# A change to a kernel

A Trainium2 kernel in raw Bass. Each change is traced through the code before it is run; then its result is given, and at the end why.

## The inputs

From the reference program:

~~~python
kernel_name = 'mk_macaron_d1_jaxref_r8_55cd96'
~~~

The reference program's inputs, by name, type and shape:

~~~text
L0_attn_x: float32 [8, 512, 128]
L0_attn_w_qkv: float32 [3072, 128]
L0_attn_w_fproj: float32 [64, 32]
L0_attn_b_fproj: float32 [64]
L0_attn_w_out: float32 [128, 1024]
L0_attn_b_out: float32 [128]
L0_ffn_gate_w: float32 [8, 128]
L0_ffn_we_gate: float32 [8, 128, 128]
L0_ffn_we_up: float32 [8, 128, 128]
L0_ffn_we_down: float32 [8, 128, 128]
L0_ffn_ws_gate: float32 [256, 128]
L0_ffn_ws_up: float32 [256, 128]
L0_ffn_ws_down: float32 [128, 256]
~~~

## The kernel

This version passes the check below. Parts that the changes do not touch are left out, as marked.

~~~python
from contextlib import ExitStack
import concourse.bass as bass
from concourse import mybir
F32 = mybir.dt.float32
F32R = mybir.dt.float32r
BF16 = mybir.dt.bfloat16
I32 = mybir.dt.int32
ALU = mybir.AluOpType
ACT = mybir.ActivationFunctionType
AX = mybir.AxisListType
P = 128
B, T, D = 8, 512, 128
TT = T // P
HEADS, DH = 16, 64
INNER = HEADS * DH
PAIRS = HEADS // 2
# ... lines 17 to 19 left out
CAPACITY = -(-5 * B * T * TOPK // (4 * E))
# ... lines 21 to 23 left out
PARTS = 4
# ... lines 25 to 34 left out
class Steps:
    def __init__(self, eng, sem, base=0):
        self.eng, self.sem, self.base, self.n = eng, sem, base, 0
    def mark(self, ins):
        ins.then_inc(self.sem, 1)
        self.n += 1
    def wait(self):
        self.eng.wait_ge(self.sem, self.base + self.n)
# ... lines 43 to 45 left out
def macaron(nc, x, w_gate_up, w_down, gate_t, w_qk, w_v, w_out, b_out, fproj, bproj,
            rope, fourier, consts, consts_b, sel, out):
    with ExitStack() as ctx:
        def sb(name, shape, dt=F32):
            return ctx.enter_context(nc.sbuf_tensor(name, shape, dt))
        def sem(name):
            return ctx.enter_context(nc.semaphore(name))
        x_tok = sb("x_tok", [P, B, TT, D])
# ... lines 54 to 60 left out
        qk_hi = sb("qk_hi", [P, PAIRS, PARTS, P], F32R)
        qk_lo = sb("qk_lo", [P, PAIRS, PARTS, P], F32R)
        v_hi = sb("v_hi", [P, INNER], F32R)
        v_lo = sb("v_lo", [P, INNER], F32R)
        wo = sb("wo", [P, PAIRS, D])
        bo = sb("bo", [P, 1])
        rope_t = sb("rope_t", [P, 2, T])
        fenc = sb("fenc", [P, 2, T])
# ... lines 69 to 74 left out
        x_hi = sb("x_hi", [P, T], F32R)
        x_lo = sb("x_lo", [P, T], F32R)
# ... lines 77 to 81 left out
        ve = sb("ve", [P, TT])
        rs = sb("rs", [P, TT])
        rsi = sb("rsi", [P, TT], I32)
        nt = sb("nt", [P, 3, TT])
        work = sb("work", [P, 3 * 4096])
        v_all = work[:, 0:4096].rearrange("p (t n) -> p t n", t=TT)
        pt = work[:, 4096:].rearrange("p (g h k q) -> p g h k q", g=2, h=2, k=TT)
        st_qk = work[:, 0:PAIRS * PARTS * P].rearrange("p (a b n) -> p a b n", a=PAIRS, b=PARTS)
        st_v = work[:, 4096:4096 + INNER]
        st_gu = work[:, 4096 + INNER:4096 + INNER + 2 * GROUPS * P]
        prob = sb("prob", [P, NP, T])
        act_g, prod = prob[:, 0:2, :], prob[:, 2:4, :]
        comb_t = sb("comb_t", [P, T], BF16)
        route = sb("route", [P, 8, TT, E])
        pair_gt = sb("pair_gt", [P, TT, E, E])
        pair_ge = sb("pair_ge", [P, TT, E, E])
        small = sb("small", [P, 8, TT])
        mask_b = sb("mask_b", [P, TT, E], BF16)
        count_b = sb("count_b", [P, E], BF16)
        count = sb("count", [P, E])
        tile_n = sb("tile_n", [P, E])
        comb3 = sb("comb3", [P, TT, SPLIT3, E], BF16)
        o_t = sb("o_t", [P, 2, T])
        q_st = sb("q_st", [P, 2, 2, T], F32R)
        k_hh = sb("k_hh", [P, 2, 2, T], F32R)
        k_ll = sb("k_ll", [P, 2, 2, T], F32R)
        hid_hi, hid_lo = k_hh[:, 0], k_ll[:, 0]
        rope_tmp = sb("rope_tmp", [P, PARTS, T])
        neg_max = sb("neg_max", [P, 2, UNITS])
        den = sb("den", [P, 2, UNITS])
        rec = sb("rec", [P, 3, UNITS])
        rec3 = sb("rec3", [P, 2, SPLIT3, 2, TT], BF16)
        rec_all = sb("rec_all", [P, T])
        st_down = work[:, 4096 + INNER + 2 * GROUPS * P:4096 + INNER + 3 * GROUPS * P]
        free = 4096 + INNER + 3 * GROUPS * P
        fourier_s, fproj_s = work[0:NF, free:free + T], work[0:NF, free + T:free + T + P]
        bproj_s = sb("bproj_s", [P, 1])
        bank = [ctx.enter_context(nc.psum_tensor(f"bank{i}", [P, T], F32)) for i in range(8)]
        in_x, in_ffn, in_att, in_small = sem("in_x"), sem("in_ffn"), sem("in_att"), sem("in_small")
# ... lines 121 to 126 stand in the diff
        q_split = sem("q_split")
        k_own_low = sem("k_own_low")
        k_far_high = sem("k_far_high")
        x_moved = sem("x_moved")
        block = ctx.enter_context(nc.Block())
        progs = {e: [] for e in ("sync", "scalar", "vector", "tensor", "gpsimd")}
        def setup_sync(sp):
            sp.dma_start(x_tok[:, 0], x[0].rearrange("(t p) d -> p t d", p=P)).then_inc(in_x0, 16)
            sp.dma_start(ident[:], consts[0]).then_inc(in_first, 16)
            sp.dma_start(gate_w[:], gate_t).then_inc(in_first, 16)
            sp.dma_start(st_gu, w_gate_up).then_inc(in_ffn, 16)
            sp.dma_start(fourier_s, fourier).then_inc(in_fourier, 16)
            sp.dma_start(fproj_s, fproj).then_inc(in_fourier, 16)
            sp.dma_start(bproj_s[:], bproj).then_inc(in_fourier, 16)
            sp.dma_start(lower[:].rearrange("p a b -> p (a b)"), consts[1][:, 0:E * E]).then_inc(in_small, 16)
            sp.dma_start(st_down, w_down).then_inc(in_ffn, 16)
            sp.dma_start(before_b[:], consts_b[0]).then_inc(in_small, 16)
            sp.dma_start(ident_b[:], consts_b[1]).then_inc(in_small, 16)
            sp.dma_start(sel_b[:].rearrange("p e m -> p (e m)"), sel).then_inc(in_small, 16)
            for b in range(1, B):
                sp.dma_start(x_tok[:, b], x[b].rearrange("(t p) d -> p t d", p=P)).then_inc(in_x, 16)
            sp.dma_start(work[:, 0:PAIRS * PARTS * P], w_qk).then_inc(in_att, 16)
            sp.dma_start(st_v, w_v).then_inc(in_att, 16)
            sp.dma_start(wo[:].rearrange("p g d -> p (g d)"), w_out).then_inc(in_att, 16)
            sp.dma_start(rope_t[:].rearrange("p a t -> p (a t)"), rope).then_inc(in_att, 16)
            sp.dma_start(bo[:], b_out).then_inc(in_att, 16)
        def setup_act(act):
            act.wait_ge(in_first, 32)
            nc.scalar.activation(gate_hi[:], gate_w[:], ACT.Copy).then_inc(w_hi_ready, 1)
            act.wait_ge(in_fourier, 48)
            act.wait_ge(fenc_ps, 1)
            nc.scalar.activation(fenc[:, 1, :], bank[6][:], ACT.Identity, bias=bproj_s[:, 0:1]).then_inc(fenc_ready, 1)
            act.wait_ge(fenc_ready, 1)
            nc.scalar.activation(fenc[:, 0, :], fenc[:, 1, :], ACT.Copy, scale=QSCALE).then_inc(fenc_ready, 1)
        def ffn_weights_high(act):
            act.wait_ge(in_ffn, 32)
            nc.scalar.activation(gu_hi[:].rearrange("p g n -> p (g n)"), st_gu, ACT.Copy).then_inc(w_hi_ready, 1)
            nc.scalar.activation(down_hi[:].rearrange("p g n -> p (g n)"), st_down, ACT.Copy).then_inc(w_hi_ready, 1)
        def setup_dve(dve):
            nc.vector.memset(ones_b[:], 1.0).then_inc(consts_ready, 1)
            nc.vector.memset(comb_t[:], 0.0).then_inc(consts_ready, 1)
        def gate_low(dve):
            dve.wait_ge(w_hi_ready, 1)
            nc.vector.tensor_tensor(gate_lo[:], gate_w[:], gate_hi[:], ALU.subtract).then_inc(w_lo_ready, 1)
        def gate_up_low(dve):
            dve.wait_ge(w_hi_ready, 2)
            nc.vector.tensor_tensor(gu_lo[:].rearrange("p g n -> p (g n)"), st_gu,
                                    gu_hi[:].rearrange("p g n -> p (g n)"), ALU.subtract).then_inc(w_lo_ready, 1)
        def down_low(dve):
            dve.wait_ge(w_hi_ready, 3)
            nc.vector.tensor_tensor(down_lo[:].rearrange("p g n -> p (g n)"), st_down,
                                    down_hi[:].rearrange("p g n -> p (g n)"), ALU.subtract).then_inc(w_lo_ready, 1)
# ... lines 179 to 181 left out
        def norm_stage(steps, n, xb):
# ... lines 183 to 187 left out
            elif n == 1:
                steps.mark(nc.vector.tensor_tensor(mv[:, :, 0], even[:, :, 1], odd[:, :, 1], ALU.add))
                steps.mark(nc.vector.tensor_tensor(mv[:, :, 1], even[:, :, 1], odd[:, :, 1], ALU.subtract))
# ... lines 191 to 193 left out
                steps.mark(nc.vector.tensor_scalar(rs[:], ve[:], 1.0 / D, EPS, ALU.mult, ALU.add))
                steps.mark(nc.vector.tensor_tensor(nt[:, 0, :], mv[:, :, 1], mv[:, :, 1], ALU.mult))
            elif n == 3:
                steps.mark(nc.vector.scalar_tensor_tensor(ve[:], nt[:, 0, :], 0.25, rs[:], ALU.mult, ALU.add))
            elif n == 4:
                steps.mark(nc.vector.tensor_scalar(rsi[:], ve[:].bitcast(I32), 1, None, ALU.logical_shift_right))
            elif n == 5:
                steps.mark(nc.vector.tensor_scalar(rs[:].bitcast(I32), rsi[:], -1, RSQRT_MAGIC, ALU.mult, ALU.add))
            elif n < LN_STAGES - 1:
                if n % 3 == 0:
                    steps.mark(nc.vector.tensor_tensor(nt[:, 0, :], ve[:], rs[:], ALU.mult))
                    steps.mark(nc.vector.tensor_scalar(nt[:, 2, :], rs[:], -0.5, None, ALU.mult))
                elif n % 3 == 1:
                    steps.mark(nc.vector.tensor_tensor(nt[:, 1, :], nt[:, 0, :], rs[:], ALU.mult))
                else:
                    steps.mark(nc.vector.scalar_tensor_tensor(rs[:], nt[:, 1, :], -3.0, nt[:, 2, :],
                                                              ALU.add, ALU.mult))
            else:
                for t in range(TT):
                    last = nc.vector.tensor_scalar(xn[:, t, :], xb(t), mean[:, t:t + 1], rs[:, t:t + 1],
                                                   ALU.subtract, ALU.mult)
                    if t < TT - 1:
                        steps.mark(last)
                return last
        def layer_norm(steps, xb):
            for n in range(LN_STAGES):
                last = norm_stage(steps, n, xb)
            return last
        def ffn(tag, last, follow=None):
            s = {n: sem(f"{tag}_{n}") for n in (
                "xn_ready", "xt_ps", "x_hi_ready", "x_lo_ready", "logits_t", "logits_copied", "logits",
                "shifted", "exps", "masks", "pos", "comb_parts", "comb_ps", "comb_ready", "gate_ps", "up_ps", "silu",
                "gated", "weight_ps", "hidden", "hid_hi_ready", "hid_lo_ready", "y_ps", "y_copied",
                "yt_ps", "x_done")}
            G, U, C = (bank[0], bank[1]), (bank[2], bank[3]), (bank[4], bank[5])
            Y, M = bank[6], bank[7]
            YT = C[1]
            M_log = M[:, 0:TT * E]
            M_comb = M[0:SPLIT3 * E, 0:T // 2].bitcast(BF16)
# ... lines 233 to 239 stand in the diff
            NORM_AT = {0: range(11, 13), 1: range(13, 15), 2: range(15, 16)}
            NORM_FIRST_AT = {0: range(0, 4), 1: range(4, 10), 2: range(10, 16)}
            ROUTE_EARLY_AT = {6: range(0, 2), 7: range(2, 5), 8: range(5, 6), 9: range(6, 8)}
            ROUTE_AT = {0: range(8, 14), 1: range(14, 20)}
            FRONT_AT, GATE_AT, LOGITS_AT, EXP_AT, POSITIONS_AT, COMBINE_AT = 4, 6, 6, 7, 2, 3
            def groups(eng, step, end, first=0):
                for k in range(first, OPEN):
                    step(0, k, False, True)
                with eng.Fori(0, B - 1) as b:
                    for k in range(OPEN, GROUPS):
                        step(b, k, True, True)
                    for k in range(OPEN):
                        step(b + 1, k, True, True)
                for k in range(OPEN, GROUPS):
                    step(B - 1, k, True, False)
                end(B)
            def group(b, k):
                return b * GROUPS + k
            def behind(b, k, lag):
                return (b, k - lag) if k >= lag else (b - 1, k - lag + GROUPS)
            def of_batch(ap, b):
                return ap[:, bass.ds(b & 1, 1), :].rearrange("p a t -> p (a t)")
            def places(early):
                if early:
                    return bank[6], lambda b: x_hi[:], lambda b: x_lo[:]
                return bank[7], lambda b: of_batch(x2_hi, b), lambda b: of_batch(x2_lo, b)
            def pe(pe, early=False):
                M, xh, xl = places(early)
                def front(b):
                    pe.wait_ge(s["xn_ready"], b + 1)
                    for t in range(TT):
                        ins = nc.tensor.transpose(M[:, t * P:(t + 1) * P], xn[:, t, :], ident[:])
                    ins.then_inc(s["xt_ps"], 1)
                def gate(b):
                    pe.wait_ge(s["x_hi_ready"], b + 1)
                    pe.wait_ge(s["x_lo_ready"], b + 1)
                    for n, (w, x_part) in enumerate(((gate_hi, xh), (gate_hi, xl), (gate_lo, xh))):
                        ins = nc.tensor.matmul(M[0:E, :], w[:], x_part(b), start=(n == 0), stop=(n == 2))
                    ins.then_inc(s["logits_t"], 1)
                def turn_logits(b):
                    pe.wait_ge(s["logits_copied"], b + 1)
                    for t in range(TT):
                        ins = nc.tensor.transpose(M[:, t * P:(t + 1) * P], log_t[:, t * P:(t + 1) * P], ident[:])
# ... lines 283 to 296 left out
                def positions(b):
                    if last and isinstance(b, int) and b == 0:
                        pe.wait_ge(att["x_done"], B)
# ... lines 300 to 325 left out
                def project(b, k, before):
                    pe.wait_ge(s["hid_lo_ready"], group(b, k + 1))
                    if k == 0 and before:
                        pe.wait_ge(s["y_copied"], b)
                    for n, (w, a) in enumerate(((down_hi, hid_hi), (down_lo, hid_hi), (down_hi, hid_lo))):
                        ins = nc.tensor.matmul(Y[:], w[:, k, :], a[:, k % 2, :], start=(k == 0 and n == 0),
                                               stop=(k == GROUPS - 1 and n == 2))
                    ins.then_inc(s["y_ps"], 1)
                def transpose_y(b):
                    pe.wait_ge(s["y_copied"], b)
                    pe.wait_ge(s["hidden"], b * E)
                    for t in range(TT):
                        ins = nc.tensor.transpose(YT[:, t * P:(t + 1) * P], y_f[:, t * P:(t + 1) * P], ident[:])
                    ins.then_inc(s["yt_ps"], 1)
                def between(b, k, before, more):
# ... lines 341 to 348 left out
                    if before or k >= LAG_Y:
                        project(*behind(b, k, LAG_Y), before)
                def step(b, k, before, more):
                    gate_up(b, k, before, more)
                    if k == LAG_Y - 1 and not before:
                        pe.wait_ge(w_lo_ready, 3)
# ... lines 355 to 365 left out
                def end(b):
                    weights(b - 1, GROUPS - 2)
                    weights(b - 1, GROUPS - 1)
                    for k in range(LAG_Y):
                        project(*behind(b, k, LAG_Y), True)
# ... lines 371 to 373 left out
                if tag == "f1":
                    pe.wait_ge(in_first, 32)
                    front(0)
                    pe.wait_ge(w_lo_ready, 1)
# ... lines 378 to 381 left out
                    pe.wait_ge(w_lo_ready, 2)
                    pe.wait_ge(fenc_ready, 1)
                groups(pe, step, end, 0 if tag == "f1" else EARLY_GROUPS)
            def act(act, early=False):
                M, xh, xl = places(early)
                def x_high(b):
                    act.wait_ge(s["xt_ps"], b + 1)
                    nc.scalar.activation(xh(b), M[:], ACT.Copy).then_inc(s["x_hi_ready"], 1)
                def copy_logits(b):
                    act.wait_ge(s["logits_t"], b + 1)
                    nc.scalar.activation(log_t, M[:], ACT.Copy).then_inc(s["logits_copied"], 1)
# ... lines 393 to 400 left out
                def hidden_high(b, k, before):
# ... lines 402 to 407 left out
                    nc.scalar.activation(hid_hi[:, k % 2, :], hid[:, k % NH, :], ACT.Copy)\
                      .then_inc(s["hid_hi_ready"], 1)
                def copy_y(b):
                    act.wait_ge(s["y_ps"], b * GROUPS)
                    nc.scalar.activation(y_f, Y[:], ACT.Copy, scale=0.5).then_inc(s["y_copied"], 1)
# ... lines 413 to 440 left out
                if tag == "f2":
                    act.wait_ge(q_split, B * PAIRS)
                    act.wait_ge(k_own_low, B * PAIRS)
                    act.wait_ge(k_far_high, B * PAIRS)
                groups(act, step, end)
            def dve(dve, early=False):
# ... lines 447 to 451 left out
                def x_low(b):
                    dve.wait_ge(s["x_hi_ready"], b + 1)
                    nc.vector.tensor_tensor(xl(b), M[:], xh(b),
                                            ALU.subtract).then_inc(s["x_lo_ready"], 1)
                def route_stage(n, b):
# ... lines 457 to 461 left out
                    elif n == 1:
                        tt(big(0), logits, per_e(small_t(0)), ALU.subtract).then_inc(s["shifted"], 1)
# ... lines 464 to 505 left out
                    elif n == 17:
                        routed.mark(tt(big(7), big(6), comb3[:, :, 0, :], ALU.subtract))
                    elif n == 18:
                        routed.mark(nc.vector.tensor_copy(comb3[:, :, 1, :], big(7)))
                    else:
                        tt(comb3[:, :, 2, :], big(7), comb3[:, :, 1, :], ALU.subtract).then_inc(s["comb_parts"], 1)
# ... lines 512 to 536 left out
                def residual(b):
                    dve.wait_ge(s["yt_ps"], b)
                    xb = x_tok[:, bass.ds(b - 1, 1), :, :].rearrange("p a t d -> p (a t d)")
                    nc.vector.tensor_tensor(xb, YT[:], xb, ALU.add).then_inc(s["x_done"], 1)
                    dve.wait_ge(s["x_done"], b)
                def norm_and_route(norms, b_norm, routes, b_route):
                    for n in range(max(len(norms), len(routes))):
                        if n < len(routes):
                            route_stage(routes[n], b_route)
                        if n < len(norms):
                            ins = norm_stage(steps, norms[n], x_tile(b_norm & (B - 1)))
                            if ins is not None:
                                ins.then_inc(s["xn_ready"], 1)
                def step(b, k, before, more):
# ... lines 551 to 557 left out
                    if k == 0 and not before and tag == "f1":
                        down_low(dve)
                        dve.wait_ge(in_x, 16 * (B - 1))
# ... lines 561 to 581 left out
                if tag == "f1":
# ... lines 583 to 590 left out
                    dve.wait_ge(w_lo_ready, 2)
# ... lines 592 to 599 left out
                with dve.Fori(0, B - 1) as b:
# ... lines 601 to 607 left out
                for k in range(OPEN, GROUPS):
                    step(B - 1, k, True, False)
                end(B)
            def pool(pool):
                def hidden_low(b, k, before):
# ... lines 613 to 615 left out
                    nc.gpsimd.tensor_tensor(hid_lo[:, k % 2, :], hid[:, k % NH, :], hid_hi[:, k % 2, :],
                                            ALU.subtract).then_inc(s["hid_lo_ready"], 1)
                for k in range(2):
                    hidden_low(0, k, False)
                with pool.Fori(0, B - 1) as b:
# ... lines 621 to 624 left out
                for k in range(2, GROUPS):
                    hidden_low(B - 1, k, True)
            def sync(sp):
                if last:
                    with sp.Fori(0, B) as b:
                        sp.wait_ge(s["x_done"], b + 1)
                        sp.dma_start(out[bass.ds(b, 1)].rearrange("a (t p) d -> p (a t) d", p=P),
                                     x_tok[:, bass.ds(b, 1)].rearrange("p a t d -> p (a t) d")).then_inc(stored, 16)
                    sp.wait_ge(stored, 16 * B)
            early_steps = []
            def early_norm(dve, n):
                if n == 0:
                    early_steps.append(Steps(dve, step_sem))
                ins = norm_stage(early_steps[0], n, lambda t: x_tok[:, 0, t, :])
                if ins is not None:
                    ins.then_inc(s["xn_ready"], 1)
            return dict(tensor=pe, scalar=act, vector=dve, gpsimd=pool, sync=sync, early_norm=early_norm, x_done=s["x_done"],
                        xn_ready=s["xn_ready"])
        def attention():
            s = {n: sem(f"att_{n}") for n in (
                "xn_ready", "xt_ps", "x_hi_ready", "x_lo_ready", "qk_ps", "roped", "added", "own_high",
                "v_ps", "v_ready", "scores", "maxes", "probs", "pt_ps", "pt_ready", "o_ps",
                "rec_ready", "rec_t_ps", "rec_t_ready", "rec_ps", "rec_copied", "o_ready",
                "y_ps", "y_copied", "yt_ps", "x_done")}
            S, PT = (bank[0], bank[1]), (bank[2], bank[3])
            O, R, J, Y = bank[4], bank[5], bank[6], bank[7]
            R_t = R[0:SPLIT3 * UNITS, 0:P // 2].bitcast(BF16)
            y_end = rope_tmp[:, 0, :]
            rec_t = comb_t[:, 0:P]
            step_sem, pool_step = dve_step["att"], sem("pool_step")
            ORDER = (2, 3, 0, 1)
            OWN = (slice(0, DH), slice(DH, P))
            FAR = (slice(DH, P), slice(0, DH))
            PARTS_AT = {0: (0,), 1: (1,), 2: (2, 3)}
            PART_BANK = (J, R, J, R)
            V_BANK = (Y, O, PT[0], PT[1])
            PV_AT = {3: 0, 4: 1, 5: 2, 7: 3}
            V_AT = (3, 4, 5, 6)
            V_PAIR = {PAIRS - 1: 0, 2: 1}
            OPEN = 3
            FRONT_PAIR, FRONT_UNIT = PAIRS - 2, 4
            NORM_AT = [(j, u) for j in range(OPEN, FRONT_PAIR) for u in (1, 3, 5, 6, 7)] + [(FRONT_PAIR, 1)]
            REC_STEPS = 5
            nothing = lambda b, j: None
# ... lines 669 to 675 stand in the diff
                    pe.wait_ge(w_lo_ready, 4)
                    pe.wait_ge(s["x_lo_ready"], 1)
                    if i:
                        pe.wait_ge(s["roped"], i)
                    for n, (w, a) in enumerate(((qk_hi, x_hi), (qk_lo, x_hi), (qk_hi, x_lo))):
                        ins = nc.tensor.matmul(Y[:], w[:, 0, ORDER[i], :], a[:], start=(n == 0), stop=(n == 2))
                    ins.then_inc(s["qk_ps"], 1)
                if k == EARLY_FRONT:
                    pe.wait_ge(ffn1["xn_ready"], B + 1)
                    for t in range(TT):
                        ins = nc.tensor.transpose(Y[:, t * P:(t + 1) * P], xn[:, t, :], ident[:])
                    ins.then_inc(s["xt_ps"], 1)
            def qk_high(act, b):
                act.wait_ge(in_att, 16 * 5)
                pair = bass.ds(b, 1)
                nc.scalar.activation(qk_hi[:, pair, 2:4], st_qk[:, pair, 2:4], ACT.Copy)
                nc.scalar.activation(qk_hi[:, pair, 0:2], st_qk[:, pair, 0:2], ACT.Copy,
                                     scale=QSCALE).then_inc(w_hi_ready, 1)
            def qk_low(dve, b):
                dve.wait_ge(w_hi_ready, b + 4)
                pair = bass.ds(b, 1)
                nc.vector.tensor_tensor(qk_lo[:, pair, 2:4], st_qk[:, pair, 2:4], qk_hi[:, pair, 2:4], ALU.subtract)
# ... lines 698 to 715 stand in the diff
                if k in EARLY_PARTS:
                    i = EARLY_PARTS[k]
# ... lines 718 to 723 stand in the diff
                with eng.Fori(0, B - 1) as b:
                    for j in range(OPEN, PAIRS):
                        pair(b, j, 2, True)
                    for j in range(OPEN):
                        pair(b + 1, j, 2, True)
                for j in range(OPEN, PAIRS):
                    pair(B - 1, j, 2, False)
                end(B - 1)
            def unit_of(b, j, u):
                return b * (PAIRS * UNITS) + (j * UNITS + u)
            def pe(pe):
                def front(b):
                    pe.wait_ge(s["xn_ready"], b)
                    for t in range(TT):
                        ins = nc.tensor.transpose(J[:, t * P:(t + 1) * P], xn[:, t, :], ident[:])
                    ins.then_inc(s["xt_ps"], 1)
                def roped(b, j, i):
                    pe.wait_ge(s["roped"], b * (PAIRS * PARTS) + (j * PARTS + i + 1))
                def project(b, j, i):
                    if i >= 2:
                        roped(b, j, i - 2)
                    for n, (w, a) in enumerate(((qk_hi, x_hi), (qk_lo, x_hi), (qk_hi, x_lo))):
                        ins = nc.tensor.matmul(PART_BANK[i][:], w[:, j % PAIRS, ORDER[i], :], a[:],
                                               start=(n == 0), stop=(n == 2))
                    ins.then_inc(s["qk_ps"], 1)
                def values(b, half, t, to=J):
                    if t and to is J:
                        pe.wait_ge(s["v_ready"], b * (2 * TT) + (half * TT + t))
                    cols = slice(half * T, (half + 1) * T)
                    tok = slice(t * P, (t + 1) * P)
                    for n, (a, w) in enumerate(((x_hi, v_hi), (x_lo, v_hi), (x_hi, v_lo))):
                        ins = nc.tensor.matmul(to[:], a[:, tok], w[:, cols], start=(n == 0), stop=(n == 2))
                    ins.then_inc(s["v_ps"], 1)
                def scores(b, j, u, first):
                    h, qt = divmod(u, TT)
                    if u == 0:
                        pe.wait_ge(q_split, b * PAIRS + (j + 1))
                        pe.wait_ge(k_own_low, b * PAIRS + (j + 1))
                        pe.wait_ge(k_far_high, b * PAIRS + (j + 1))
# ... lines 763 to 791 left out
                def reciprocals(b, j):
                    pe.wait_ge(s["rec_t_ready"], b * PAIRS + (j + 1))
                    for qt in range(TT):
                        for h in range(2):
                            ins = nc.tensor.matmul(R[h * DH:(h + 1) * DH, qt * P:(qt + 1) * P],
                                                   sel_b[:, h * TT + qt, 0:DH], rec_t, start=True, stop=True)
                    ins.then_inc(s["rec_ps"], 1)
                def project_out(b, j):
                    pe.wait_ge(s["o_ready"], b * PAIRS + (j + 1))
                    j = j % PAIRS
                    nc.tensor.matmul(Y[:], wo[:, j, :], o_t[:, j % 2, :], start=(j == 0),
# ... lines 803 to 809 left out
                def pair(b, j, before, more):
                    nxt = more or j < PAIRS - 1
                    batch_before = not (isinstance(b, int) and b == 0)
                    for u in range(UNITS):
                        scores(b, j, u, before == 0)
                        if not more and (j, u) == (FRONT_PAIR, FRONT_UNIT):
                            roped(b, j + 1, 2)
# ... lines 817 to 821 left out
                        if nxt:
# ... lines 823 to 828 left out
                            for i in PARTS_AT.get(u, ()):
                                project(b, j + 1, i)
                        if (j, u) == (FRONT_PAIR, FRONT_UNIT) and more:
                            roped(b, j + 1, 2)
                            front(b + 1)
                        if j in V_PAIR and u in V_AT and (more or j != PAIRS - 1):
                            if u == V_AT[0]:
                                roped(b, j + 1, 2)
                            values(b + 1 if j == PAIRS - 1 else b, V_PAIR[j], V_AT.index(u))
                        if u >= LAG:
                            transposes(b, j, u - LAG, before == 0)
                        elif before:
                            transposes(b, j - 1, UNITS - LAG + u)
                        if before and u in PV_AT:
                            apply_v(b, j - 1, PV_AT[u], before == 1)
                        if before and u == 5:
                            if nxt:
                                roped(b, j + 1, 3)
                            transpose_reciprocals(b, j - 1)
                        if before == 2 and u == 6:
                            if j == 2 and batch_before:
                                pe.wait_ge(s["x_done"], b)
                            project_out(b, j - 2)
                        if before and u == 6:
                            reciprocals(b, j - 1)
                        if j == 2 and u == 1 and batch_before:
                            transpose_y(b, y_t)
                def end(b):
                    j = PAIRS - 1
                    for u in range(UNITS - LAG, UNITS):
                        transposes(b, j, u)
                    pe.wait_ge(s["rec_copied"], b * PAIRS + j)
                    transpose_reciprocals(b, j)
                    project_out(b, j - 1)
                    for k in range(TT):
                        apply_v(b, j, k)
                    reciprocals(b, j)
                    pe.wait_ge(x_moved, 2)
                    ffn_early["gate_up"](0, 0, False, True)
                    project_out(b, j)
                    ffn_early["gate_up"](0, 1, False, True)
# ... lines 870 to 879 stand in the diff
            def act(act):
                def x_high(b):
                    act.wait_ge(s["xt_ps"], b + 1)
                    nc.scalar.activation(x_hi[:], J[:], ACT.Copy).then_inc(s["x_hi_ready"], 1)
                def values(b, half, t, of=J):
                    act.wait_ge(s["v_ps"], b * (2 * TT) + (half * TT + t + 1))
                    nc.scalar.activation(v_all[:, t, half * T:(half + 1) * T], of[:], ACT.Copy)\
                      .then_inc(s["v_ready"], 1)
                def exponentials(b, j, u, first):
                    act.wait_ge(s["maxes"], unit_of(b, j, u + 1))
                    if not first or u >= NP:
                        act.wait_ge(s["pt_ps"], unit_of(b, j, u + 1 - NP))
                    nc.scalar.activation(prob[:, u % NP, :], S[u % 2][:], ACT.Exp,
                                         bias=neg_max[:, j % 2, u:u + 1],
                                         accum_out=den[:, j % 2, u:u + 1]).then_inc(s["probs"], 1)
                def move(b, j, u):
                    h, qt = divmod(u, TT)
                    act.wait_ge(s["pt_ps"], unit_of(b, j, u + 1))
                    nc.scalar.activation(pt[:, j % 2, h, :, qt * P:(qt + 1) * P],
                                         PT[u % 2][:].rearrange("p (k q) -> p k q", q=P),
                                         ACT.Copy).then_inc(s["pt_ready"], 1)
                def far_high(b, j):
                    act.wait_ge(s["added"], b * (2 * PAIRS) + (2 * j + 1))
                    for h in range(2):
                        ins = nc.scalar.activation(k_hh[FAR[h], j % 2, h, :], rope_tmp[OWN[h], 2, :], ACT.Copy)
                    ins.then_inc(k_far_high, 1)
                def copy_reciprocals(b, j):
                    act.wait_ge(s["rec_t_ps"], b * PAIRS + (j + 1))
                    nc.scalar.activation(rec_t[0:SPLIT3 * UNITS, :], R_t, ACT.Copy).then_inc(s["rec_t_ready"], 1)
                def spread_reciprocals(b, j, before):
                    act.wait_ge(s["rec_ps"], b * PAIRS + (j + 1))
                    if before == 2:
                        act.wait_ge(s["o_ready"], b * PAIRS + j)
                    nc.scalar.activation(rec_all[:], R[:], ACT.Copy).then_inc(s["rec_copied"], 1)
                def copy_y(b, to):
                    act.wait_ge(s["y_ps"], b * PAIRS)
                    nc.scalar.activation(to, Y[:], ACT.Identity, bias=bo[:, 0:1]).then_inc(s["y_copied"], 1)
                ffn_early = ffn2["scalar"](act, early=True)
                def pair(b, j, before, more):
                    nxt = more or j < PAIRS - 1
                    batch_before = not (isinstance(b, int) and b == 0)
                    for u in range(UNITS):
# ... lines 922 to 924 left out
                        if not more and (j, u) == (FRONT_PAIR + 1, 1):
                            act.wait_ge(q_split, B * PAIRS)
                            act.wait_ge(k_own_low, B * PAIRS)
                            ffn_early["copy_logits"](0)
                        if not more and (j, u) == (FRONT_PAIR + 1, 4):
                            ffn_early["exponentials"](0)
                            nc.scalar.activation(q_st[:, 0, 0, :], x_hi[:], ACT.Copy).then_inc(x_moved, 1)
# ... lines 932 to 954 left out
                act.wait_ge(w_lo_ready, W_ALL)
# ... lines 956 to 959 left out
            def dve(dve):
                def x_low(b):
                    dve.wait_ge(s["x_hi_ready"], b + 1)
                    nc.vector.tensor_tensor(x_lo[:], J[:], x_hi[:], ALU.subtract).then_inc(s["x_lo_ready"], 1)
                def rope_part(b, j, i):
                    dve.wait_ge(s["qk_ps"], b * (PAIRS * PARTS) + (j * PARTS + i + 1))
                    nc.vector.tensor_tensor(rope_tmp[:, ORDER[i], :], PART_BANK[i][:], rope_t[:, ORDER[i] % 2, :],
                                            ALU.mult).then_inc(s["roped"], 1)
                def k_own_high(b, j):
                    dve.wait_ge(s["added"], b * (2 * PAIRS) + (2 * j + 1))
                    for h in range(2):
                        ins = nc.vector.tensor_copy(k_hh[OWN[h], j % 2, h, :], rope_tmp[OWN[h], 2, :])
                    ins.then_inc(s["own_high"], 1)
                def k_far_low(b, j):
                    dve.wait_ge(s["own_high"], b * PAIRS + (j + 1))
                    for h in range(2):
                        steps.mark(nc.vector.tensor_tensor(k_ll[FAR[h], j % 2, h, :], rope_tmp[OWN[h], 2, :],
                                                           k_hh[OWN[h], j % 2, h, :], ALU.subtract))
                def q_high(b, j):
                    dve.wait_ge(s["added"], b * (2 * PAIRS) + (2 * j + 2))
                    for h in range(2):
                        steps.mark(nc.vector.tensor_copy(q_st[OWN[h], j % 2, h, :], rope_tmp[OWN[h], 0, :]))
                def q_low(b, j):
                    steps.wait()
                    for h in range(2):
                        ins = nc.vector.tensor_tensor(q_st[FAR[h], j % 2, h, :], rope_tmp[OWN[h], 0, :],
                                                      q_st[OWN[h], j % 2, h, :], ALU.subtract)
# ... lines 987 to 991 left out
                def reciprocals(b, j, n):
# ... lines 993 to 999 left out
                    elif n == 2:
                        steps.mark(nc.vector.tensor_tensor(rec[:, 1, :], rec[:, 0, :], parts[0], ALU.subtract))
                    elif n == 3:
                        steps.mark(nc.vector.tensor_copy(parts[1], rec[:, 1, :]))
                    else:
                        nc.vector.tensor_tensor(parts[2], rec[:, 1, :], parts[1],
                                                ALU.subtract).then_inc(s["rec_ready"], 1)
                def normalise(b, j):
                    dve.wait_ge(s["o_ps"], b * PAIRS + (j + 1))
                    dve.wait_ge(s["rec_copied"], b * PAIRS + (j + 1))
                    nc.vector.tensor_tensor(o_t[:, j % 2, :], O[:], rec_all[:], ALU.mult).then_inc(s["o_ready"], 1)
                def residual(b):
                    dve.wait_ge(s["yt_ps"], b)
                    which = slice(b - 1, b) if isinstance(b, int) else bass.ds(b - 1, 1)
                    xb = x_tok[:, which, :, :].rearrange("p a t d -> p (a t d)")
                    nc.vector.tensor_tensor(xb, Y[:], xb, ALU.add).then_inc(s["x_done"], 1)
                    dve.wait_ge(s["x_done"], b)
                ffn_early = {}
                ROUTE_AT = {3: (0, 1), 5: (2, 3), 6: (4, 5), 7: (6, 7)}
                def pair(b, j, before, more):
                    nxt = more or j < PAIRS - 1
                    batch_before = not (isinstance(b, int) and b == 0)
                    for u in range(UNITS):
                        maxima(b, j, u)
                        if not more and (j, u) == (FRONT_PAIR, FRONT_UNIT):
                            ffn_early.update(ffn2["vector"](dve, early=True))
                            ffn_early["x_low"](0)
                        if not more and j == FRONT_PAIR + 1:
                            for n in ROUTE_AT.get(u, ()):
                                ffn_early["route_stage"](n, 0)
                        if before and 1 <= u < REC_STEPS:
                            reciprocals(b, j - 1, u)
                        if nxt:
                            for i in PARTS_AT.get(u, ()):
                                rope_part(b, j + 1, i)
                            {3: k_own_high, 4: k_far_low, 5: q_high, 6: q_low}.get(u, nothing)(b, j + 1)
                        if before == 2 and u == 0:
                            normalise(b, j - 2)
                        if before and u == 0:
                            reciprocals(b, j - 1, 0)
                        if (j, u) == (FRONT_PAIR, FRONT_UNIT) and more:
                            x_low(b + 1)
                        if j == 2 and u == 2 and batch_before:
                            residual(b)
                        if more and (j, u) in NORM_AT:
                            ins = norm_stage(steps, NORM_AT.index((j, u)), x_tile(b + 1))
                            if ins is not None:
                                ins.then_inc(s["xn_ready"], 1)
                        if not more and (j, u) in NORM_AT:
                            ffn2["early_norm"](dve, NORM_AT.index((j, u)))
                def end(b):
                    j = PAIRS - 1
                    early_routed.append(ffn_early["routed"].n)
                    nc.vector.tensor_copy(q_st[:, 1, 0, :], x_lo[:]).then_inc(x_moved, 1)
                    normalise(b, j - 1)
                    for n in range(REC_STEPS):
                        reciprocals(b, j, n)
                    normalise(b, j)
# ... lines 1058 to 1065 stand in the diff
                q_low(0, 0)
                for j in range(OPEN):
                    pair(0, j, min(j, 2), True)
                first = steps.n
                per = LN_STEPS + (REC_STEPS - 1 + 4) * PAIRS
                with dve.Fori(0, B - 1) as b:
                    steps = Steps(dve, step_sem, b * per + first)
                    for j in range(OPEN, PAIRS):
                        pair(b, j, 2, True)
                    for j in range(OPEN):
                        pair(b + 1, j, 2, True)
                    assert steps.n == per, (steps.n, per)
                steps = Steps(dve, step_sem, (B - 1) * per + first)
                for j in range(OPEN, PAIRS):
                    pair(B - 1, j, 2, False)
                end(B - 1)
            def pool(pool):
                def rotate(g, parity):
                    tmp = lambda part: rope_tmp[:, part, :]
                    steps = Steps(pool, pool_step, g * 3)
                    pool.wait_ge(s["roped"], g * PARTS + 2)
                    steps.link(nc.gpsimd.tensor_tensor(tmp(3), tmp(3), fenc[:, 1, :], ALU.add))
                    nc.gpsimd.tensor_tensor(tmp(2), tmp(2), tmp(3), ALU.add).then_inc(s["added"], 1)
                    pool.wait_ge(s["roped"], g * PARTS + PARTS)
                    steps.link(nc.gpsimd.tensor_tensor(tmp(1), tmp(1), fenc[:, 0, :], ALU.add))
                    nc.gpsimd.tensor_tensor(tmp(0), tmp(0), tmp(1), ALU.add).then_inc(s["added"], 1)
                    pool.wait_ge(s["added"], g * 2 + 2)
                    pool.wait_ge(s["own_high"], g + 1)
                    steps.link(nc.gpsimd.tensor_tensor(k_ll[OWN[0], parity, 0, :], tmp(2)[OWN[0]],
                                                       k_hh[OWN[0], parity, 0, :], ALU.subtract))
                    nc.gpsimd.tensor_tensor(k_ll[OWN[1], parity, 1, :], tmp(2)[OWN[1]],
                                            k_hh[OWN[1], parity, 1, :], ALU.subtract).then_inc(k_own_low, 1)
                    pool.wait_ge(k_own_low, g + 1)
                pool.wait_ge(fenc_ready, 2)
                with pool.Fori(0, B * PAIRS // 2) as two:
                    rotate(two * 2, 0)
                    rotate(two * 2 + 1, 1)
            return dict(tensor=pe, scalar=act, vector=dve, gpsimd=pool, x_done=s["x_done"],
                        early=dict(tensor=early_pe, scalar=early_act, vector=early_dve, fill_at=FILL_AT,
# ... lines 1105 to 1109 left out
        ffn1, ffn2 = ffn("f1", False, follow=att["early"]), ffn("f2", True)
# ... lines 1111 to 1115 left out
        def _(act):
            setup_act(act)
            ffn1["scalar"](act)
# ... lines 1119 to 1121 left out
        def _(dve):
            setup_dve(dve)
            ffn1["vector"](dve)
# ... lines 1125 to 1127 left out
        def _(pe):
            setup_pe(pe)
            ffn1["tensor"](pe)
# ... lines 1131 to 1133 left out
        def _(pool):
            ffn1["gpsimd"](pool)
            att["gpsimd"](pool)
            ffn2["gpsimd"](pool)
def kernel(L0_attn_x, L0_attn_w_qkv, L0_attn_w_fproj, L0_attn_b_fproj, L0_attn_w_out, L0_attn_b_out,
# ... lines 1139 to 1149 left out
    qk = qk.reshape(PARTS, PAIRS, P, D).transpose(3, 1, 0, 2)
# ... lines 1151 to 1154 left out
    fproj = a(L0_attn_w_fproj).T
    freqs = np.float32(10000.0) ** (-np.arange(0, DH, 2, dtype=np.float32) / np.float32(DH))
    pos = np.arange(T, dtype=np.float32)
    angles = (pos[:, None] * freqs[None, :]).astype(np.float32).astype(np.float64)
    cos = np.repeat(np.cos(angles), 2, axis=1).T
    sin = np.repeat(np.sin(angles), 2, axis=1).T * np.where(np.arange(DH) < half, -1.0, 1.0)[:, None]
# ... lines 1161 to 1168 left out
    before = np.triu(np.ones((P, P), np.float32), 1)
# ... lines 1170 to 1173 left out
    arrays = {
# ... lines 1175 to 1177 left out
        "gate_t": a(L0_ffn_gate_w).T,
        "w_qk": qk.reshape(P, -1),
        "w_v": wqkv[2].reshape(INNER, D).T,
# ... lines 1181 to 1196 left out
    out = nc.dram_tensor("out", (B, T, D), F32, kind="ExternalOutput").ap()
# ... lines 1198 to 1200 left out
~~~

## The check

Each version is built for the chip and then run in the instruction-level simulator with its race detector on. The run must end, and the outputs must be finite and agree with the reference within bounds. A version can fail by a data race, a semaphore race, a deadlock, NaN or inf, wrong values, a read of memory that it has not written, or a refusal by the build. The simulator fills memory that was never written with NaN and refuses most reads of bytes that still belong to an earlier tile.

## Change 1, to the kernel above

~~~diff
--- before.py
+++ after.py
@@ -121,6 +121,7 @@
         in_first, in_fourier, in_x0 = sem("in_first"), sem("in_fourier"), sem("in_x0")
         consts_ready = sem("consts_ready")
         w_hi_ready, w_lo_ready = sem("w_hi_ready"), sem("w_lo_ready")
+        v_hi_ready = sem("v_hi_ready")
         fenc_ps, fenc_ready = sem("fenc_ps"), sem("fenc_ready")
         dve_step = {ph: sem(f"dve_step_{ph}") for ph in ("setup", "f1", "att", "f2")}
         stored = sem("stored")
@@ -233,7 +234,7 @@
             step_sem, route_sem = dve_step[tag], sem(f"{tag}_route_step")
             x2_hi, x2_lo = q_st[:, 0], q_st[:, 1]
             hid = work[:, 4096 + INNER:4096 + INNER + NH * T].rearrange("p (n t) -> p n t", n=NH)
-            y_f, log_t = rope_tmp[:, 0, :], rope_tmp[:, 1, :]
+            y_f, log_t = o_t[:, 0, :], rope_tmp[:, 1, :]
             LAG_Y = 4
             OPEN = 4
             NORM_EARLY_AT = {5: range(0, 1), 6: range(1, 4), 7: range(4, 7), 8: range(7, 9), 9: range(9, 11)}
@@ -669,7 +670,8 @@
             W_ALL = 3 + PAIRS + 2
             FILL_AT = 5
             EARLY_FRONT = 5
-            EARLY_PARTS = {7: 0, 8: 1}
+            EARLY_PARTS = {6: 0, 7: 1, 8: 2, 9: 3}
+            EARLY_V = {4: 0, 9: 1}
             def early_pe(pe, k):
                 if k in EARLY_PARTS:
                     i = EARLY_PARTS[k]
@@ -698,18 +700,13 @@
                 nc.vector.scalar_tensor_tensor(qk_lo[:, pair, 0:2], st_qk[:, pair, 0:2], QSCALE,
                                                qk_hi[:, pair, 0:2], ALU.mult, ALU.subtract).then_inc(w_lo_ready, 1)
             def early_act(act, k):
-                if k in (FILL_AT + 1, FILL_AT + 2):
-                    cols = slice((k - FILL_AT - 1) * T, (k - FILL_AT) * T)
-                    nc.scalar.activation(v_hi[:, cols], st_v[:, cols], ACT.Copy).then_inc(w_hi_ready, 1)
+                if k in EARLY_V:
+                    cols = slice(EARLY_V[k] * T, (EARLY_V[k] + 1) * T)
+                    nc.scalar.activation(v_hi[:, cols], st_v[:, cols], ACT.Copy).then_inc(v_hi_ready, 1)
                 if k == EARLY_FRONT:
                     act.wait_ge(s["xt_ps"], 1)
                     nc.scalar.activation(x_hi[:], Y[:], ACT.Copy).then_inc(s["x_hi_ready"], 1)
             def early_dve(dve, k):
-                if k in (FILL_AT + 1, FILL_AT + 2):
-                    cols = slice((k - FILL_AT - 1) * T, (k - FILL_AT) * T)
-                    dve.wait_ge(w_hi_ready, 3 + PAIRS + k - FILL_AT)
-                    nc.vector.tensor_tensor(v_lo[:, cols], st_v[:, cols], v_hi[:, cols],
-                                            ALU.subtract).then_inc(w_lo_ready, 1)
                 if k == EARLY_FRONT:
                     dve.wait_ge(s["x_hi_ready"], 1)
                     nc.vector.tensor_tensor(x_lo[:], Y[:], x_hi[:], ALU.subtract).then_inc(s["x_lo_ready"], 1)
@@ -718,6 +715,11 @@
                     dve.wait_ge(s["qk_ps"], i + 1)
                     nc.vector.tensor_tensor(rope_tmp[:, ORDER[i], :], Y[:], rope_t[:, ORDER[i] % 2, :],
                                             ALU.mult).then_inc(s["roped"], 1)
+                if k in EARLY_V:
+                    cols = slice(EARLY_V[k] * T, (EARLY_V[k] + 1) * T)
+                    dve.wait_ge(v_hi_ready, EARLY_V[k] + 1)
+                    nc.vector.tensor_tensor(v_lo[:, cols], st_v[:, cols], v_hi[:, cols],
+                                            ALU.subtract).then_inc(w_lo_ready, 1)
             def pairs(eng, pair, end):
                 for j in range(OPEN):
                     pair(0, j, min(j, 2), True)
@@ -870,10 +872,8 @@
                     transpose_y(b + 1, y_end)
                 pe.wait_ge(w_lo_ready, W_ALL)
                 pe.wait_ge(s["x_lo_ready"], 1)
-                for i in range(len(EARLY_PARTS), PARTS):
-                    if PART_BANK[i] is R:
-                        pe.wait_ge(ffn1["x_done"], B)
-                    project(0, 0, i)
+                pe.wait_ge(ffn1["x_done"], B)
+                roped(0, 0, PARTS - 1)
                 for t in range(TT):
                     values(0, 0, t, V_BANK[t])
                 pairs(pe, pair, end)
@@ -1058,8 +1058,6 @@
                     residual(b + 1)
                 assert len(NORM_AT) == LN_STAGES
                 steps = Steps(dve, step_sem)
-                for i in range(len(EARLY_PARTS), PARTS):
-                    rope_part(0, 0, i)
                 k_own_high(0, 0)
                 k_far_low(0, 0)
                 q_high(0, 0)
~~~

### Trace

1. The diff, hunk by hunk.
 - New semaphore `v_hi_ready`.
 - `y_f` moves from `rope_tmp[:, 0, :]` to `o_t[:, 0, :]` for f1 and f2; `log_t` stays in `rope_tmp[:, 1, :]`.
 - `EARLY_PARTS` becomes {6:0, 7:1, 8:2, 9:3}; `EARLY_V = {4:0, 9:1}` is new.
 - `early_act` makes the `v_hi` halves at k=4 and k=9 and increments `v_hi_ready` instead of `w_hi_ready`.
 - `early_dve` makes the `v_lo` halves after the rope part, waiting on `v_hi_ready`, still incrementing `w_lo_ready`.
 - PE loses the late `project(0, 0, i)` loop and gains waits for `x_done` of f1 and for `roped`.
 - DVE loses the late `rope_part(0, 0, i)` loop.

2. `v_hi_ready` counts. ACT increments it once at k=4 and once at k=9. DVE waits `EARLY_V[k] + 1`, so 1 and 2. One engine increments, in order, and nothing else waits on it. The printed `w_hi_ready` waits are 1, 2, 3 and `b + 4` for b=0..7, at most 11. Remaining increments are 1 (gate) + 2 (gu, down) + 8 (`qk_high`) = 11. If the v half at k=4 of the last batch precedes the last fill at `FILL_AT = 5`, the old shared counter would have let `qk_low` of pair 7 through early. The separate semaphore removes that. Closed.

3. `w_lo_ready` counts. Setup gives 3, `qk_low` gives 8, the v halves give 2: 13, and `W_ALL = 3 + PAIRS + 2 = 13`. Does an earlier v increment satisfy a threshold in place of a weight? The intermediate waits 1, 2, 3 and 4 lie long before the last batch, where the front of batch B happens; only the full 13 remains after. All increments come from DVE. Closed.

4. Source of the v halves. ACT reads `st_v = work[:, 4096:5120]`. `qk_high` on ACT executes `act.wait_ge(in_att, 16 * 5)`, and that covers all five loads including `w_v`. In the last batch ACT has passed it for earlier pairs, so k=4 is late enough. DVE sees the load through `v_hi_ready`. `hid` begins at 4096 + INNER, so it does not touch `st_v`. `pt` overlays `st_v` in attention, but ACT waits `w_lo_ready` 13 beforehand. Closed by `act.wait_ge(w_lo_ready, W_ALL)`.

5. `y_f` in `o_t` during f1. It has the same F32 dtype and T columns. Copy, transpose and residual are ordered by `y_ps`, `y_copied` and `yt_ps` as named. Attention writes `o_t[:, 0]` first in `normalise(0, 0)` on DVE at j=2, u=0. Before that, DVE ran f1's `end(B)`, whose `residual` waits `yt_ps` at B, after the last PE read of `y_f`. Closed on the printed lines.

6. `y_f` in `o_t` during f2. The last attention reads of `o_t` are `project_out(b, j - 1)` (slot 0, pair 6) and `project_out(b, j)` (slot 1) on PE. ACT writes `y_f` in `copy_y` after `y_ps` of f2 reaches GROUPS, incremented by later matmuls. The Trainium skill says MATMULs start and complete in program order, so those reads are over. DVE's last write there, `normalise(B-1, 6)`, precedes the PE read through `o_ready`. Closed. Other f1/f2 users of `o_t`, if any, would be in left-out lines.

7. Rope parts 2 and 3 now land during f1. `ORDER = (2, 3, 0, 1)`: part 2 writes `rope_tmp[0]` at k=8, part 3 writes `rope_tmp[1]` at k=9. Slot 0 was `y_f`, and f1's final `copy_y` would have hit it; with step 5 that is gone. Slot 1 is `log_t`. Does PE still read it? Batch 7's logits are turned while batch 6 runs (`LOGITS_AT = 6` with `more`), and DVE routing for batch 7 consumes those logits before its stages 8 to 19 at k=0 and 1. DVE at k=9 of batch 7 is later than both. Closed.

8. Bank 7. The early parts use attention's `Y` = bank 7, which is f1's `M`. At k=5 PE transposes into it, ACT reads it for `x_hi`, DVE reads it for `x_lo`. At k=6 PE waits `x_lo_ready` 1, and DVE waited `x_hi_ready` first, so both readers are done. At k=7, 8, 9 PE waits `roped` 1, 2, 3, so each part is read before it is overwritten. f1's positions and combine sit at k=2 and 3, before k=5. No two engines hold the bank at once.

9. Can the tighter spacing deadlock? Trip k=6: PE waits DVE's k=5 work, which waits ACT's k=5 work, which waits PE's `xt_ps` at k=5. Every arrow goes to an earlier or equal step, ending at PE k=5. Trip k=9: PE waits `roped` 3 from DVE at k=8, which waits `qk_ps` 3 from PE at k=8. DVE at k=9 waits `qk_ps` 4, then `v_hi_ready` 2 from ACT at k=9; ACT's early function at k=9 waits on nothing. Same-step DVE-on-ACT waits and one-step PE-on-DVE waits existed before at k=6..8. The calls of the early functions are in left-out lines; whether k=4 and k=9 are reached is not printed. `GROUPS` is not printed either, but `NORM_EARLY_AT` and `ROUTE_EARLY_AT` have keys up to 9, so a step 9 exists. The last batch with `more` False runs k from `OPEN = 4`, which fits key 4.

10. Start of PE attention. `roped(0, 0, PARTS - 1)` waits 0 + 0 + 3 + 1 = 4. DVE's four early parts give exactly 4. Then `values(0, 0, t, V_BANK[t])` writes banks 7, 4, 2, 3. Bank 7's reader is finished by `roped` 4; banks 4, 2 and 3 belonged to f1 and are covered by `x_done` at B. The former conditional wait is now unconditional, so nothing was lost with the loop.

11. Next pair's projections. `project(0, 1, 0)` writes J = bank 6, f1's `Y`, whose last reader `copy_y` precedes `transpose_y`, then `x_done`. `project(0, 1, 1)` writes R = bank 5, f1's `YT`, read by `residual` before `x_done` B. Both are behind the wait in step 10. Parts 2 and 3 wait `roped` 5 and 6. Closed by `pe.wait_ge(ffn1["x_done"], B)`.

12. Pool and DVE. `rotate(0)` may start before DVE leaves f1: it waits `roped` 2 and 4 and adds in place in `rope_tmp`, which f1 no longer uses. It writes `k_ll` (f1's `hid_lo`) only after `own_high` 1, from DVE after f1's end. ACT's `far_high` writes `k_hh` after ACT's own final `copy_y`, when `y_ps` shows the projections done. DVE's `rope_part(0, 1, 0)` follows `maxima(0, 0, 0)`, whose scores wait `q_split`, `k_own_low` and `k_far_high`. Closed. `Steps` counts do not include rope parts, so `first` and `per` stand.

13. Weighing. Counts, buffers and banks agree. The riskiest new access is part 2's write of `rope_tmp[:, 0, :]` while f1 still runs, closed by `y_f = o_t[:, 0, :]`. What remains is the left-out call sites for k=4 and k=9, where a missing call would hang. The forecast is a pass.

Verdict before the run: it passes the check (chance of passing: 83 in 100).

### Result

The version passed the check.

## Why change 1 passed

A near version failed with a data race:

~~~text
RaceCondition: Single-core race (core 0)
READ(qk_hi) without proper synchronization with prior op WRITE(qk_hi) which is Activation instruction #202, but this READ is only synchronized with Activation instructions through #200.
Prior Instruction I-302 : ACT Activation wait:S[in_att]>=80 out=[dt.float32r@qk_hi_set+3840:[[4096, 128], [1, 256]]] in=[dt.float32@work_set+3840:[[12288, 128], [1, 256]], 0, 1, 0] func=ActivationFunctionType.Copy 
Current Instruction I-2129 : DVE TensorTensor wait:S[w_hi_ready]>=11 out=[dt.float32r@qk_lo_set+3840:[[4096, 128], [1, 256]]] in=[dt.float32@work_set+3840:[[12288, 128], [1, 256]], dt.float32r@qk_hi_set+3840:[[4096, 128], [1, 256]]] op=AluOpType.subtract 
~~~

From that version to this one:

~~~diff
--- before.py
+++ after.py
@@ -122,4 +122,5 @@
         consts_ready = sem("consts_ready")
         w_hi_ready, w_lo_ready = sem("w_hi_ready"), sem("w_lo_ready")
+        v_hi_ready = sem("v_hi_ready")
         fenc_ps, fenc_ready = sem("fenc_ps"), sem("fenc_ready")
         dve_step = {ph: sem(f"dve_step_{ph}") for ph in ("setup", "f1", "att", "f2")}
@@ -702,5 +703,5 @@
                 if k in EARLY_V:
                     cols = slice(EARLY_V[k] * T, (EARLY_V[k] + 1) * T)
-                    nc.scalar.activation(v_hi[:, cols], st_v[:, cols], ACT.Copy).then_inc(w_hi_ready, 1)
+                    nc.scalar.activation(v_hi[:, cols], st_v[:, cols], ACT.Copy).then_inc(v_hi_ready, 1)
                 if k == EARLY_FRONT:
                     act.wait_ge(s["xt_ps"], 1)
@@ -717,5 +718,5 @@
                 if k in EARLY_V:
                     cols = slice(EARLY_V[k] * T, (EARLY_V[k] + 1) * T)
-                    dve.wait_ge(w_hi_ready, 3 + PAIRS + (0 if k < FILL_AT else 2))
+                    dve.wait_ge(v_hi_ready, EARLY_V[k] + 1)
                     nc.vector.tensor_tensor(v_lo[:, cols], st_v[:, cols], v_hi[:, cols],
                                             ALU.subtract).then_inc(w_lo_ready, 1)
~~~

The weak place is the first `v_hi` half. `EARLY_V = {4: 0, 9: 1}` moves it ahead of `FILL_AT = 5`, where the last `qk_high` likely runs (the call is left out). In the near version that copy incremented `w_hi_ready`. Before pair 7 the counter holds 3 + 7 = 10; the v copy makes it 11, and `qk_low` for pair 7 waits `b + 4` = 11. DVE could then read `qk_hi` before ACT had written it.

The message shows this: I-2129, `wait:S[w_hi_ready]>=11`, reads `qk_hi` at 3840, which is pair 7's parts 2:4 (7·512 + 256), while I-302 writes them. The READ is synchronized with Activation only through #200, and the write is #202. The message does not name #200.

`.then_inc(v_hi_ready, 1)` leaves `w_hi_ready` with 1 + 2 + 8 = 11 increments, so 11 requires pair 7's last copy. `dve.wait_ge(v_hi_ready, EARLY_V[k] + 1)` orders each half by its own count. The older kernel's v copies came at 6 and 7, after the fill, which protected the shared counter. The rule, a count means only what its increments were, follows from the code and the message.

On a chip. No chip run of this version is shown, and a pass in the simulator leaves that open.

The trace in hindsight. The forecast was right, and step 2 decided it: it named the shared-counter hazard that the near version hit.

Step 3 is false in "The intermediate waits 1, 2, 3 and 4 lie long before the last batch" and in "only the full 13 remains after". `pe.wait_ge(w_lo_ready, 4)` stands in `early_pe` under `EARLY_PARTS`, so it is met in the last batch at steps 6 to 9. It still holds: the fourth DVE increment is `qk_low` of pair 0, ahead of any v half.

Step 5 says "Closed on the printed lines", which is too strong: the body of f1's `end` on DVE, where `residual` for batch B would be called, is left out. Steps 7, 9 and 12 also rest partly on left-out bodies (logits turn, early calls, `maxima`). The pass settles in the simulator the doubts over the k=4 and k=9 calls and early use of `rope_tmp`.

To carry over. When a producer is moved earlier on an engine and shares a counting semaphore with other producers, recount each threshold in the new increment order: the moved increment can stand in for the one a waiter needs, unless it has its own semaphore.
